# A change to a kernel

A Trainium2 kernel in Tile for eight cores. Each change is traced through the code before it is run; then its result is given, and at the end why.

## The reference

~~~python
import numpy as np
import jax
import jax.numpy as jnp
def _softmax(x, axis=-1):
    return jax.nn.softmax(x, axis=axis)
def _gelu(x):
    return jax.nn.gelu(x, approximate=True)
def _silu(x):
    return jax.nn.silu(x)
def _sigmoid(x):
    return jax.nn.sigmoid(x)
def _layernorm(x, axis=-1, eps=1e-05):
    m = jnp.mean(x, axis=axis, keepdims=True)
    v = jnp.var(x, axis=axis, keepdims=True)
    return (x - m) / jnp.sqrt(v + eps)
def _scatter_add(tgt, idx, src, axis=0):
    return tgt.at[idx].add(src)
def _segment_sum(src, seg, n):
    return jax.ops.segment_sum(src, seg, n)
kernel_name = 'mk_xattn_ffn_d1_seqx_r4_76f07a'
def setup_float32(seed: int=0):
    np.random.seed(seed)
    _w = jnp.asarray
    def _rec_inputs():
        import jax
        import jax.numpy as jnp
        _rk = jax.random.key(0)
        x = 7.22e-05 + 1 * jax.random.normal(jax.random.fold_in(_rk, 1), (4, 1024, 256), jnp.float32)
        _lenS = 1024 - jax.random.randint(jax.random.fold_in(_rk, 7), (4,), 0, max(1, 1024 // 4) + 1, jnp.int32)
        _lenS2 = 77 - jax.random.randint(jax.random.fold_in(_rk, 8), (4,), 0, max(1, 77 // 4) + 1, jnp.int32)
        _ctx_1024P = jax.random.normal(jax.random.fold_in(_rk, 11), (4, 16, 256), jnp.float32)
        _ctx_1024c = jax.random.dirichlet(jax.random.fold_in(_rk, 511), 0.3 * jnp.ones((16,), jnp.float32), (4, 77))
        _ctx_1024t = jnp.einsum('bsk,bkd->bsd', _ctx_1024c, _ctx_1024P)
        _ctx_1024t = _ctx_1024t * jax.lax.rsqrt(jnp.mean(jnp.square(_ctx_1024t)) + 1e-12) * 0.953939
        ctx_1024 = 4.13588e-05 + 0.999923 * (_ctx_1024t + 0.3 * jax.random.normal(jax.random.fold_in(_rk, 611), (4, 77, 256), jnp.float32))
        return (x, ctx_1024)
    x, ctx_1024 = _rec_inputs()
    def _L0_xattn_setup():
        import jax, jax.numpy as jnp
        import numpy as np
        H = 16
        D_MODEL = 256
        D_K = D_MODEL // H
        key = jax.random.key(0)
        ks = jax.random.split(key, 11)
        B, S = (4, 512)
        scale_in = 1.0 / np.sqrt(D_MODEL)
        inp = {'q': jax.random.normal(ks[0], (B, S, D_MODEL), jnp.float32), 'k': jax.random.normal(ks[1], (B, S, D_MODEL), jnp.float32), 'v': jax.random.normal(ks[2], (B, S, D_MODEL), jnp.float32), 'Wq': jax.random.normal(ks[3], (D_MODEL, D_MODEL), jnp.float32) * scale_in, 'bq': jnp.zeros((D_MODEL,), jnp.float32), 'Wk': jax.random.normal(ks[4], (D_MODEL, D_K), jnp.float32) * scale_in, 'bk': jnp.zeros((D_K,), jnp.float32), 'Wv': jax.random.normal(ks[5], (D_MODEL, D_K), jnp.float32) * scale_in, 'bv': jnp.zeros((D_K,), jnp.float32), 'Wo': jax.random.normal(ks[6], (D_MODEL, D_MODEL), jnp.float32) * scale_in, 'bo': jnp.zeros((D_MODEL,), jnp.float32)}
        return inp
    _L0_xattn_all = _L0_xattn_setup()
    _L0_xattn_in = {k: v for k, v in _L0_xattn_all.items() if k in ('Wq', 'bq', 'Wk', 'bk', 'Wv', 'bv', 'Wo', 'bo')}
    del _L0_xattn_all
    def _L0_ffn_setup():
        import jax, jax.numpy as jnp
        import numpy as np
        HIDDEN = 256
        INTER = 1024
        key = jax.random.key(0)
        k1, k2, k3, k4, k5 = jax.random.split(key, 5)
        hidden_states = jax.random.normal(k1, (4, 512, HIDDEN), dtype=jnp.float32)
        W1 = jax.random.normal(k2, (HIDDEN, INTER), dtype=jnp.float32) * (1.0 / np.sqrt(HIDDEN))
        b1 = jax.random.normal(k3, (INTER,), dtype=jnp.float32) * 0.02
        W2 = jax.random.normal(k4, (INTER, HIDDEN), dtype=jnp.float32) * (1.0 / np.sqrt(INTER))
        b2 = jax.random.normal(k5, (HIDDEN,), dtype=jnp.float32) * 0.02
        return {'hidden_states': hidden_states, 'W1': W1, 'b1': b1, 'W2': W2, 'b2': b2}
    _L0_ffn_all = _L0_ffn_setup()
    _L0_ffn_in = {k: v for k, v in _L0_ffn_all.items() if k in ('W1', 'b1', 'W2', 'b2')}
    del _L0_ffn_all
    return {'x': x, 'ctx_1024': ctx_1024, 'L0_xattn_Wq': _L0_xattn_in['Wq'], 'L0_xattn_bq': _L0_xattn_in['bq'], 'L0_xattn_Wk': _L0_xattn_in['Wk'], 'L0_xattn_bk': _L0_xattn_in['bk'], 'L0_xattn_Wv': _L0_xattn_in['Wv'], 'L0_xattn_bv': _L0_xattn_in['bv'], 'L0_xattn_Wo': _L0_xattn_in['Wo'], 'L0_xattn_bo': _L0_xattn_in['bo'], 'L0_ffn_W1': _L0_ffn_in['W1'], 'L0_ffn_b1': _L0_ffn_in['b1'], 'L0_ffn_W2': _L0_ffn_in['W2'], 'L0_ffn_b2': _L0_ffn_in['b2']}
def reference_float32(x, ctx_1024, L0_xattn_Wq, L0_xattn_bq, L0_xattn_Wk, L0_xattn_bk, L0_xattn_Wv, L0_xattn_bv, L0_xattn_Wo, L0_xattn_bo, L0_ffn_W1, L0_ffn_b1, L0_ffn_W2, L0_ffn_b2):
    import jax
    import jax.numpy as jnp
    def _L0_xattn_ref(q, k, v, Wq, bq, Wk, bk, Wv, bv, Wo, bo):
        import jax, jax.numpy as jnp
        import numpy as np
        H = 16
        D_MODEL = 256
        D_K = D_MODEL // H
        B, S, _ = q.shape
        qh = (q @ Wq + bq).reshape(B, S, H, D_K).transpose(0, 2, 1, 3)
        kh = k @ Wk + bk
        vh = v @ Wv + bv
        scores = jnp.einsum('bhqd,bkd->bhqk', qh, kh) / jnp.sqrt(jnp.float32(D_K))
        p = jax.nn.softmax(scores, axis=-1)
        out = jnp.einsum('bhqk,bkd->bhqd', p, vh)
        out = out.transpose(0, 2, 1, 3).reshape(B, S, H * D_K)
        return out @ Wo + bo
    def _L0_ffn_ref(hidden_states, W1, b1, W2, b2):
        import jax, jax.numpy as jnp
        import numpy as np
        HIDDEN = 256
        INTER = 1024
        h = jax.nn.relu(jnp.einsum('bsh,hi->bsi', hidden_states, W1) + b1)
        return jnp.einsum('bsi,ih->bsh', h, W2) + b2
    x = x + _L0_xattn_ref(_layernorm(x, axis=-1), ctx_1024, ctx_1024, L0_xattn_Wq, L0_xattn_bq, L0_xattn_Wk, L0_xattn_bk, L0_xattn_Wv, L0_xattn_bv, L0_xattn_Wo, L0_xattn_bo)
    x = x + _L0_ffn_ref(_layernorm(x, axis=-1), L0_ffn_W1, L0_ffn_b1, L0_ffn_W2, L0_ffn_b2)
    return x
_drawn_inputs = setup_float32
def setup_float32(seed=0):
    import zlib
    import numpy as np
    out = dict(_drawn_inputs(seed))
    spreads = {'L0_xattn_bq': (0.0, 0.326),
     'L0_xattn_bk': (0.0, 0.8),
     'L0_xattn_bv': (0.0, 0.1),
     'L0_xattn_bo': (0.0, 0.1)}
    factors = {'L0_ffn_b1': 5.297, 'L0_ffn_b2': 3.77}
    for name, (base, spread) in spreads.items():
        noise = np.random.default_rng([zlib.crc32(name.encode()), seed]).standard_normal(out[name].shape)
        drawn = base * np.exp(spread * noise) if base else spread * noise
        out[name] = jnp.asarray(drawn.astype(out[name].dtype))
    for name, factor in factors.items():
        out[name] = (out[name] * factor).astype(out[name].dtype)
    return out
def setup_inputs():
    return {k: jnp.asarray(v).astype(jnp.bfloat16) for k, v in setup_float32(0).items()}
def reference(**inputs):
    out = reference_float32(**{k: v.astype(jnp.float32) for k, v in inputs.items()})
    return jax.tree.map(lambda v: v.astype(jnp.bfloat16), out)
~~~

## The kernel

This version passes the check below.

~~~python
from contextlib import ExitStack
from concourse import bass, mybir
from concourse.libnrt import PhysicalAddress, logical_to_physical_core_id, get_dma_mask_from_physical
BF = mybir.dt.bfloat16
F32 = mybir.dt.float32
AF = mybir.ActivationFunctionType
ALU = mybir.AluOpType
ET = mybir.EngineType
D, H, DK, S, NK = 256, 16, 16, 512, 77
GH = 8
CW, NCH = 128, 5
INTER = 1024
EPS = 1e-5
R_MIN, R_MAX = 1e-15, 1e15
NT = 4
KACT = 0
ND = 4
B2TAG = 's'
POOLZ, POOLRS = (), ('a2', 'a3')
EVB = 'AAP'
EVA, EVO, EVF = 'AADA', 'AAAA', 'AAAA'
LATE = (2, 3)
DONE = (0, 1, 2, 3)
ORDER = """
bn_a0 +20 ctx_tp bg_a0 rsL_a0 wkr ctxT0 rsE_a0 ctxT1 +6 k_mm z_a0 bq_tp kbd_d +2 tp_a0 bq_cp v_mm ev_a0 v_ext +2
q_mm0 bn_a1 v_bd b1_tp bg_a1 b1_cp qt0 rsL_a1 bn_a3 rsE_a1 +9 s_mm0_0 z_a1 s_mm0_1 nb1 bg_a3 exp0_0 bn_a2 tp_a1
rs_a3 s_mm0_2 ev_a1 bg_a2 pv0_0 exp0_2 rs_a2 q_mm1 exp0_1 z_a3 qt1 tp_a3 pv0_1 xb1 pv0_2 z_a2 ev_a3 s_mm1_0 rc0
s_mm1_1 xb2 exp1_0 on0 tp_a2 q_mm3 ev_a2 exp1_1 tp_o0 xb0 pv1_0 qt3 s_mm1_2 q_mm2 exp1_2 pv1_1 xb3 s_mm3_0 ev_o0 qt2
pv1_2 s_mm3_1 exp3_0 rc1 b1r s_mm3_2 wo_mm0 on1 exp3_2 s_mm2_0 y1_0 exp3_1 tp_o1 pv3_0 s_mm2_1 bn_f0 ev_o1 pv3_1
pv3_2 exp2_0 s_mm2_2 bg_f0 wo_mm1 rc3 rsL_f0 on3 b2_mm exp2_2 y1_1 rsE_f0 exp2_1 tp_o3 z_f0 pv2_0 bn_f1 ev_o3 tp_f0
pv2_1 b2x pv2_2 wo_mm3 ev_f0 bg_f1 rc2 y1b0 rsL_f1 f1D0 on2 rsE_f1 y1b1 z_f1 tp_o2 f1A0_0 g_cnt ev_o2 tp_f1 f1A0_1
y1_3 ev_f1 g_mm wo_mm2 rlD0 rlA0_7 y1b3 f1A1_0 rlA0_6 f1A1_1 rlA0_5 y1_2 f2A00 rlA0_4 bn_f3 f1D1 y1b2 rlA1_7 rlA1_4
bg_f3 bn_f2 f2A10 rlA1_6 rsL_f3 f2D0 g_tot bg_f2 rlA1_5 rlD1 rsE_f3 rsL_f2 f2A01 f2A11 z_f3 rsE_f2 f2D1 z_f2 yo0
tp_f3 TL tp_f2 yo1 ev_f3 ev_f2 BR f1D3 f1A2_0 rlD3 f1A2_1 f1D2 rlA2_6 rlA2_7 f1A3_0 rlA2_4 rlD2 f1A3_1 rlA2_5 f2A02
rlA3_6 f2A12 rlA3_4 f2D2 rlA3_7 rlA3_5 f2A03 yo2 f2A13 f2D3 yo3
"""
def input_shard_spec():
    return {"x": (("core_a", "core_b"), "hbm", None), "ctx_1024": (("core_a", "core_b"), None, None)}
def chunk_heads(c):
    lo, hi = c * CW, min((c + 1) * CW, GH * NK) - 1
    return lo // NK, hi // NK + 1
class Kernel:
    def __init__(self, tc, ins, out, st):
        self.tc, self.nc, self.ins, self.out = tc, tc.nc, ins, out
        self.const = st.enter_context(tc.sbuf_pool(name="const", bufs=1))
        self.work = st.enter_context(tc.sbuf_pool(name="work", bufs=4))
        self.ps_tp = st.enter_context(tc.psum_pool(name="ps_tp", bufs=2))
        self.ps_mm = st.enter_context(tc.psum_pool(name="ps_mm", bufs=2))
        self.ps_s = st.enter_context(tc.psum_pool(name="ps_s", bufs=3))
        self.ps_o = st.enter_context(tc.psum_pool(name="ps_o", bufs=1))
        self.events = {}
    def ev(self, name, fn, *args):
        self.events[name] = (fn, args)
    def emit(self):
        names = [n for n in ORDER.split() if not n.startswith("+")]
        assert sorted(names) == sorted(self.events), set(names) ^ set(self.events)
        for n in ORDER.split():
            if n.startswith("+"):
                self.warmup(int(n[1:]))
            else:
                fn, args = self.events[n]
                fn(*args)
    def setup(self):
        nc, ins, const = self.nc, self.ins, self.const
        nc.scalar.preload_act_table_set("natural_log_exp_and_others")
        warm = const.tile([128, 128], BF, name="warm")
        self.wps = self.ps_o.tile([128, 512], F32, name="wps", tag="o")
        nc.vector.memset(warm[:], 0.0)
        ctx_sb = const.tile([128, D], BF, name="ctx_sb")
        nc.vector.memset(ctx_sb[64:128, :], 0.0)
        brow = const.tile([32, 128], BF, name="brow")
        nc.vector.memset(brow[:], 0.0)
        bqrow = const.tile([32, 128], BF, name="bqrow")
        nc.vector.memset(bqrow[:], 0.0)
        xv = ins["x"][0].rearrange("(p t) d -> p t d", t=NT)
        self.x = const.tile([128, NT, D], BF, name="x")
        wk = const.tile([128, 2, DK], BF, name="wk")
        wv = const.tile([128, 2, DK], BF, name="wv")
        self.wq = const.tile([128, 2, D], BF, name="wq")
        bkr = const.tile([1, GH, DK], BF, name="bkr")
        bv_bc = const.tile([128, DK], BF, name="bv_bc")
        bo_bc = const.tile([128, D], BF, name="bo_bc")
        self.wo = const.tile([128, 2, D], BF, name="wo")
        self.w1 = const.tile([128, 2, INTER], BF, name="w1")
        self.w2 = const.tile([128, 8, D], BF, name="w2")
        b2_bc = const.tile([128, D], BF, name="b2_bc")
        def cols(name):
            return ins[name].rearrange("(c p) n -> p c n", p=128)
        nc.sync.dma_start(out=self.x[:, 0, :], in_=xv[:, 0, :])
        nc.sync.dma_start(out=ctx_sb[0:NK, :], in_=ins["ctx_1024"][0])
        nc.sync.dma_start(out=wk[:], in_=cols("L0_xattn_Wk"))
        nc.sync.dma_start(out=self.wq[:], in_=cols("L0_xattn_Wq"))
        nc.sync.dma_start(out=bqrow[0:2, :], in_=ins["L0_xattn_bq"].rearrange("(c p) -> c p", p=128))
        nc.sync.dma_start(out=wv[:], in_=cols("L0_xattn_Wv"))
        nc.sync.dma_start(out=bv_bc[:], in_=ins["L0_xattn_bv"][None, :].broadcast_to([128, DK]))
        nc.sync.dma_start(out=self.x[:, 1, :], in_=xv[:, 1, :])
        nc.sync.dma_start(out=self.x[:, 2, :], in_=xv[:, 2, :])
        nc.sync.dma_start(out=self.x[:, 3, :], in_=xv[:, 3, :])
        nc.sync.dma_start(out=self.w2[:], in_=cols("L0_ffn_W2"))
        nc.sync.dma_start(out=b2_bc[:], in_=ins["L0_ffn_b2"][None, :].broadcast_to([128, D]))
        nc.sync.dma_start(out=self.wo[:], in_=cols("L0_xattn_Wo"))
        nc.sync.dma_start(out=bo_bc[:], in_=ins["L0_xattn_bo"][None, :].broadcast_to([128, D]))
        nc.sync.dma_start(out=self.w1[:], in_=cols("L0_ffn_W1"))
        nc.gpsimd.dma_start(out=bkr[:], in_=ins["L0_xattn_bk"][None, None, :].broadcast_to([1, GH, DK]))
        ident = self.ident = const.tile([128, 128], BF, name="ident")
        nc.gpsimd.memset(ident[:], 1.0)
        nc.gpsimd.affine_select(out=ident[:], in_=ident[:], pattern=[[-1, 128]], compare_op=ALU.is_equal,
                                fill=0.0, base=0, channel_multiplier=1)
        self.eps = const.tile([128, 1], F32, name="eps")
        nc.vector.memset(self.eps[:], EPS)
        nc.gpsimd.dma_start(out=brow[0:8, :], in_=ins["L0_ffn_b1"].rearrange("(c p) -> c p", p=128))
        if POOLRS:
            self.mhalf = const.tile([128, 1], F32, name="mhalf")
            nc.gpsimd.memset(self.mhalf[:], -0.5)
        mask1 = const.tile([128, GH], BF, name="mask1")
        nc.gpsimd.memset(mask1[:], 1.0)
        nc.gpsimd.affine_select(out=mask1[:], in_=mask1[:], pattern=[[-16, GH]], compare_op=ALU.is_ge,
                                fill=0.0, base=0, channel_multiplier=1)
        nc.gpsimd.affine_select(out=mask1[:], in_=mask1[:], pattern=[[16, GH]], compare_op=ALU.is_ge,
                                fill=0.0, base=15, channel_multiplier=-1)
        if KACT:
            self.mask1f = const.tile([128, GH], F32, name="mask1f")
            nc.gpsimd.tensor_copy(self.mask1f[:], mask1[:])
        self.ident_ones = const.tile([128, 1], BF, name="ones_col")
        nc.vector.memset(self.ident_ones[:], 1.0)
        ones = const.tile([1, 128], BF, name="ones")
        nc.vector.memset(ones[:], 1.0)
        self.kbd = const.tile([128, NCH * CW], BF, name="kbd")
        nc.vector.memset(self.kbd[:, GH * NK:], 0.0)
        vext = const.tile([128, NCH, DK + 1], BF, name="vext")
        nc.vector.memset(vext[:, :, DK:DK + 1], 1.0)
        mask2 = const.tile([128, NCH, GH], BF, name="mask2")
        nc.gpsimd.memset(mask2[:], 1.0)
        nc.gpsimd.affine_select(out=mask2[:], in_=mask2[:], pattern=[[CW, NCH], [-NK, GH]], compare_op=ALU.is_ge,
                                fill=0.0, base=0, channel_multiplier=1)
        nc.gpsimd.affine_select(out=mask2[:], in_=mask2[:], pattern=[[-CW, NCH], [NK, GH]], compare_op=ALU.is_ge,
                                fill=0.0, base=NK - 1, channel_multiplier=-1)
        self.brow, self.bqrow, self.wk, self.wv, self.bkr, self.ones, self.mask1, self.mask2 = brow, bqrow, wk, wv, bkr, ones, mask1, mask2
        self.vext, self.bv_bc, self.bo_bc, self.b2_bc, self.ctx_sb, self.warm = vext, bv_bc, bo_bc, b2_bc, ctx_sb, warm
    def warmup(self, n):
        for i in range(n):
            self.nc.tensor.matmul(self.wps[:, 0:128], self.warm[:, 0:128], self.warm[:, 0:128], start=True, stop=True)
    def plan_setup(self):
        nc, const = self.nc, self.const
        wkr = const.tile([128, 2, GH, DK], BF, name="wkr")
        ctxT = const.tile([128, 2, 3, NK], BF, name="ctxT")
        ctxTf = ctxT[:].rearrange("p c r k -> p c (r k)")
        kbdv = self.kbd[:, 0:GH * NK].rearrange("p (h k) -> p h k", k=NK)
        bcol = self.bcol = const.tile([128, 32], F32, name="bcol")
        self.vbd = const.tile([128, NCH, GH, DK + 1], BF, name="vbd")
        self.xb = const.tile([128, NT, D], BF, name="xb")
        self.nb1 = const.tile([128, ND], F32, name="nb1")
        b1r = const.tile([128, ND, 128], BF, name="b1r")
        self.b2x = const.tile([128, D], F32, name="b2x")
        d = {}
        def ctx_tp():
            d["cps"] = self.ps_tp.tile([128, 2, 128], BF, name="cps", tag="tp")
            for c in range(2):
                nc.tensor.transpose(d["cps"][:, c, :], self.ctx_sb[:, c * 128:(c + 1) * 128], self.ident[:])
        def k_mm():
            kps = d["kps"] = self.ps_mm.tile([128, NK], F32, name="kps", tag="mm")
            for c in range(2):
                nc.tensor.matmul(kps[:], wkr[:, c].rearrange("p r d -> p (r d)"), ctxTf[:, c, 0:NK],
                                 start=(c == 0), stop=False)
            nc.tensor.matmul(kps[:], self.bkr[:].rearrange("a r d -> a (r d)"), self.ones[:, 0:NK], start=False, stop=True)
        def kbd_part(h0, h1):
            nc.vector.tensor_tensor(
                out=kbdv[:, h0:h1, :], in0=d["kps"][:].unsqueeze(1).broadcast_to([128, h1 - h0, NK]),
                in1=self.mask1[:, h0:h1].unsqueeze(2).broadcast_to([128, h1 - h0, NK]), op=ALU.mult)
        bqcol = self.bqcol = const.tile([128, 32], F32, name="bqcol")
        def brow_tp(src, name):
            d[name] = self.ps_tp.tile([128, 32], BF, name=name, tag="tp")
            nc.tensor.transpose(d[name][:], src[:], self.ident[0:32, 0:32])
        def v_mm():
            vps = d["vps"] = self.ps_mm.tile([128, NCH, DK], F32, name="vps", tag="mm")
            for ch in range(NCH):
                off = (ch * CW) % NK
                for c in range(2):
                    nc.tensor.matmul(vps[:, ch, :], ctxTf[:, c, off:off + CW], self.wv[:, c, :],
                                     start=(c == 0), stop=(c == 1))
        def v_ext():
            nc.vector.tensor_tensor(out=self.vext[:, :, 0:DK], in0=d["vps"][:],
                                    in1=self.bv_bc[:].unsqueeze(1).broadcast_to([128, NCH, DK]), op=ALU.add)
        def v_bd():
            nc.gpsimd.tensor_tensor(
                out=self.vbd[:], in0=self.vext[:].unsqueeze(2).broadcast_to([128, NCH, GH, DK + 1]),
                in1=self.mask2[:].unsqueeze(3).broadcast_to([128, NCH, GH, DK + 1]), op=ALU.mult)
        def xb(t):
            nc.gpsimd.tensor_tensor(out=self.xb[:, t, :], in0=self.x[:, t, :], in1=self.bo_bc[:], op=ALU.add)
        def b2_mm():
            d["b2"] = getattr(self, "ps_" + B2TAG).tile([128, D], F32, name="b2ps", tag=B2TAG)
            for m in range(ND):
                nc.tensor.matmul(d["b2"][:], b1r[:, m, :], self.w2[:, m, :], start=(m == 0), stop=(m == ND - 1))
        def kbd_act(h):
            nc.scalar.activation(out=kbdv[:, h, :], in_=d["kps"][:], func=AF.Copy, scale=self.mask1f[:, h:h + 1])
        ev = self.ev
        ev("wkr", lambda: nc.vector.tensor_copy(wkr[:], self.wk[:].unsqueeze(2).broadcast_to([128, 2, GH, DK])))
        ev("ctx_tp", ctx_tp)
        ev("ctxT0", lambda: nc.scalar.copy(out=ctxT[:, :, 0], in_=d["cps"][:, :, 0:NK]))
        ev("ctxT1", lambda: nc.scalar.copy(out=ctxT[:, :, 1:3], in_=ctxT[:, :, 0:1].broadcast_to([128, 2, 2, NK])))
        ev("k_mm", k_mm)
        ev("kbd_d", kbd_part, 0, GH - KACT)
        for h in range(GH - KACT, GH):
            ev(f"kbd_a{h}", kbd_act, h)
        ev("bq_tp", brow_tp, self.bqrow, "bqps")
        copy = {"A": nc.scalar.copy, "D": nc.vector.tensor_copy}
        ev("bq_cp", lambda: copy[EVB[0]](out=bqcol[:], in_=d["bqps"][:]))
        ev("b1_tp", brow_tp, self.brow, "bps")
        ev("b1_cp", lambda: copy[EVB[1]](out=bcol[:], in_=d["bps"][:]))
        ev("v_mm", v_mm)
        ev("v_ext", v_ext)
        ev("v_bd", v_bd)
        for t in range(NT):
            ev(f"xb{t}", xb, t)
        ev("nb1", lambda: nc.gpsimd.tensor_scalar(out=self.nb1[:], in0=bcol[:, 0:ND], scalar1=-1.0, scalar2=None, op0=ALU.mult))
        ev("b1r", lambda: {"P": nc.gpsimd.tensor_copy, **copy}[EVB[2]](out=b1r[:], in_=bcol[:, 0:ND].unsqueeze(2).broadcast_to([128, ND, 128])))
        ev("b2_mm", b2_mm)
        ev("b2x", lambda: nc.vector.tensor_tensor(out=self.b2x[:], in0=d["b2"][:], in1=self.b2_bc[:], op=ALU.add))
    def plan_tile(self, t):
        nc, work, ev = self.nc, self.work, self.ev
        d = {}
        def ln(name, src, zpool):
            stats = work.tile([128, 6], F32, name=f"st_{name}", tag="st")
            mv = work.tile([128, 2], F32, name=f"mv_{name}", tag="mv")
            rstd = work.tile([128, 1], F32, name=f"rs_{name}", tag="rs")
            z = work.tile([128, D], BF, name=f"z_{name}", tag="z")
            def rs_pool():
                nc.gpsimd.tensor_tensor(out=rstd[:], in0=mv[:, 1:2], in1=self.eps[:], op=ALU.add)
                nc.gpsimd.tensor_tensor(out=rstd[:], in0=rstd[:], in1=self.mhalf[:], op=ALU.pow)
            ev(f"bn_{name}", lambda: nc.vector.bn_stats(out=stats[:], in_=src()))
            ev(f"bg_{name}", lambda: nc.vector.bn_aggr(out=mv[:], in_=stats[:]))
            if name in POOLRS:
                ev(f"rs_{name}", rs_pool)
            else:
                ev(f"rsL_{name}", lambda: nc.scalar.activation(out=rstd[:], in_=mv[:, 1:2], func=AF.Ln,
                                                               bias=self.eps[:, 0:1], scale=1.0))
                ev(f"rsE_{name}", lambda: nc.scalar.activation(out=rstd[:], in_=rstd[:], func=AF.Exp, scale=-0.5))
            eng = nc.gpsimd if zpool else nc.vector
            ev(f"z_{name}", lambda: eng.tensor_scalar(out=z[:], in0=src(), scalar1=mv[:, 0:1], scalar2=rstd[:],
                                                      op0=ALU.subtract, op1=ALU.mult))
            return z
        def transposed(src, name, eng):
            dst = self.z2t[:, t] if name[0] == "f" else work.tile([128, 2, 128], BF, name=f"t_{name}", tag=f"t{name[0]}")[:]
            def tp():
                d[name] = self.ps_tp.tile([128, 2, 128], BF, name=f"tp_{name}", tag="tp")
                for c in range(2):
                    nc.tensor.transpose(d[name][:, c, :], src[:, c * 128:(c + 1) * 128], self.ident[:])
            def evac():
                if eng == "A":
                    nc.scalar.copy(out=dst, in_=d[name][:])
                else:
                    nc.vector.tensor_copy(dst, d[name][:])
            ev(f"tp_{name}", tp)
            ev(f"ev_{name}", evac)
            return dst
        z1 = ln(f"a{t}", lambda: self.x[:, t, :], f"a{t}" in POOLZ)
        zt = transposed(z1, f"a{t}", EVA[t])
        qt = work.tile([128, 2, 128], BF, name=f"qt{t}", tag="qt")
        pt = work.tile([128, 2 * NCH, 128], BF, name=f"pt{t}", tag="pt")
        on = work.tile([128, D], BF, name=f"on{t}", tag="on")
        y1 = work.tile([128, D], BF, name=f"y1_{t}", tag="y1")
        y1b = self.y1b[:, t, :]
        ht = work.tile([128, 8, 128], BF, name=f"ht{t}", tag="ht")
        def q_mm():
            d["q"] = self.ps_mm.tile([128, 2, 128], F32, name=f"qps{t}", tag="mm")
            for m in range(2):
                for c in range(2):
                    nc.tensor.matmul(d["q"][:, m, :], self.wq[:, c, m * 128:(m + 1) * 128], zt[:, c, :],
                                     start=(c == 0), stop=(c == 1))
        ev(f"q_mm{t}", q_mm)
        ev(f"qt{t}", lambda: nc.vector.tensor_tensor(
            out=qt[:], in0=d["q"][:], in1=self.bqcol[:, 0:2].unsqueeze(2).broadcast_to([128, 2, 128]), op=ALU.add))
        def s_mm(i0, n):
            d["s", i0] = self.ps_s.tile([128, 4, 128], F32, name=f"s{t}_{i0}", tag="s")
            for j in range(n):
                m, ch = divmod(i0 + j, NCH)
                nc.tensor.matmul(d["s", i0][:, j, :], self.kbd[:, ch * CW:(ch + 1) * CW], qt[:, m, :], start=True, stop=True)
        def s_exp(i0, n):
            nc.scalar.activation(out=pt[:, i0:i0 + n, :], in_=d["s", i0][:, 0:n, :], func=AF.Exp, scale=0.25)
        def pv(i0, n):
            if i0 == 0:
                d["o"] = self.ps_o.tile([128, H, DK + 1], F32, name=f"o{t}", tag="o")
            for i in range(i0, i0 + n):
                m, ch = divmod(i, NCH)
                h0, h1 = chunk_heads(ch)
                nc.tensor.matmul(d["o"][:, m * GH + h0:m * GH + h1, :], pt[:, i, :], self.vbd[:, ch, h0:h1, :],
                                 start=(i == 0), stop=(i == 2 * NCH - 1), skip_group_check=True)
        for j, (i0, n) in enumerate(((0, 4), (4, 4), (8, 2))):
            ev(f"s_mm{t}_{j}", s_mm, i0, n)
            ev(f"exp{t}_{j}", s_exp, i0, n)
            ev(f"pv{t}_{j}", pv, i0, n)
        r = self.r[:, t, :]
        ev(f"rc{t}", lambda: nc.vector.reciprocal(out=r, in_=d["o"][:, :, DK]))
        ev(f"on{t}", lambda: nc.vector.tensor_tensor(
            out=on[:].rearrange("p (h d) -> p h d", d=DK), in0=d["o"][:, :, 0:DK],
            in1=r.unsqueeze(2).broadcast_to([128, H, DK]), op=ALU.mult))
        ot = transposed(on, f"o{t}", EVO[t])
        def wo_mm():
            d["y"] = self.ps_mm.tile([128, D], F32, name=f"yps{t}", tag="mm")
            for c in range(2):
                nc.tensor.matmul(d["y"][:], ot[:, c, :], self.wo[:, c, :], start=(c == 0), stop=(c == 1))
        ev(f"wo_mm{t}", wo_mm)
        ev(f"y1_{t}", lambda: nc.vector.tensor_tensor(out=y1[:], in0=d["y"][:], in1=self.xb[:, t, :], op=ALU.add))
        ev(f"y1b{t}", lambda: nc.gpsimd.tensor_tensor(out=y1b, in0=y1[:], in1=self.b2x[:], op=ALU.add))
        z2 = ln(f"f{t}", lambda: y1[:], False)
        z2t = transposed(z2, f"f{t}", EVF[t])
        def f1_mm(m0, ms):
            if (m0,) not in d:
                d[(m0,)] = self.ps_s.tile([128, 4, 128], F32, name=f"h{t}_{m0}", tag="s")
            for m in ms:
                for c in range(2):
                    nc.tensor.matmul(d[(m0,)][:, m - m0, :], self.w1[:, c, m * 128:(m + 1) * 128], z2t[:, c, :],
                                     start=(c == 0), stop=(c == 1))
        def relu_act(m):
            nc.scalar.activation(out=ht[:, m, :], in_=d[(4,)][:, m - 4, :], func=AF.Relu, bias=self.bcol[:, m:m + 1], scale=1.0)
        def relu_dve(m0, ma, mb):
            nc.vector.tensor_tensor(out=ht[:, ma:mb, :], in0=d[(m0,)][:, ma - m0:mb - m0, :],
                                    in1=self.nb1[:, ma:mb].unsqueeze(2).broadcast_to([128, mb - ma, 128]), op=ALU.max)
        def f2_mm(ms):
            if "f" not in d:
                d["f"] = self.ps_mm.tile([128, D], F32, name=f"fps{t}", tag="mm")
                d["n"] = 0
            for m in ms:
                d["n"] += 1
                nc.tensor.matmul(d["f"][:], ht[:, m, :], self.w2[:, m, :], start=(d["n"] == 1), stop=(d["n"] == 8))
        ev(f"f1A{t}_0", f1_mm, 4, (7, 6))
        ev(f"f1A{t}_1", f1_mm, 4, (5, 4))
        ev(f"f1D{t}", f1_mm, 0, (0, 1, 2, 3))
        for m in range(ND, 8):
            ev(f"rlA{t}_{m}", relu_act, m)
        if ND > 4:
            ev(f"rlE{t}", relu_dve, 4, 4, ND)
        ev(f"rlD{t}", relu_dve, 0, 0, 4)
        ev(f"f2A0{t}", f2_mm, (7, 6))
        ev(f"f2A1{t}", f2_mm, (5, 4))
        ev(f"f2D{t}", f2_mm, (0, 1, 2, 3))
        ev(f"yo{t}", lambda: nc.vector.tensor_tensor(out=self.yo[:, t, :], in0=d["f"][:], in1=y1b, op=ALU.add))
    def plan_guard(self):
        nc, const = self.nc, self.const
        n = NT * H
        ok = const.tile([128, n], F32, name="ok")
        cnt = const.tile([128, 1], F32, name="cnt")
        cntb = const.tile([128, 1], BF, name="cntb")
        self.total = const.tile([1, 1], mybir.dt.int32, name="total")
        d = {}
        def count():
            r = self.r[:].rearrange("p t h -> p (t h)")
            nc.vector.tensor_scalar(out=ok[:], in0=r, scalar1=R_MIN, scalar2=None, op0=ALU.is_ge)
            nc.vector.scalar_tensor_tensor(out=ok[:], in0=r, scalar=R_MAX, in1=ok[:], op0=ALU.is_le, op1=ALU.mult,
                                           accum_out=cnt[:])
            nc.vector.tensor_copy(cntb[:], cnt[:])
        def total():
            d["n"] = self.ps_tp.tile([1, 2], F32, name="nps", tag="tp")
            nc.tensor.matmul(d["n"][:, 0:1], cntb[:], self.ident_ones[:], start=True, stop=True)
        def load():
            d["good"] = nc.values_load(self.total[0:1, 0:1], min_val=0, max_val=128 * n,
                                       skip_runtime_bounds_check_because="a count of 128 * n flags")
        def branch():
            with self.tc.If(d["good"] < 128 * n):
                self.bank = self.ps_o.tile([128, 512], F32, name="gbank", tag="o")
                self.tbank = self.ps_tp.tile([128, 2, 128], BF, name="gtbank", tag="tp")
                with self.tc.For_i(0, NT, 1) as t:
                    self.safe_attention(t)
                if len(LATE) < NT:
                    with self.tc.For_i(0, NT - len(LATE), 1) as t:
                        self.safe_ffn(t)
        self.ev("g_cnt", count)
        self.ev("g_mm", total)
        self.ev("g_tot", lambda: nc.vector.tensor_copy(self.total[:], d["n"][:, 0:1]))
        self.ev("TL", load)
        self.ev("BR", branch)
    def ln_now(self, src, z):
        nc, work = self.nc, self.work
        stats = work.tile([128, 6], F32, name="gst", tag="gst", bufs=1)
        mv = work.tile([128, 2], F32, name="gmv", tag="gmv", bufs=1)
        rstd = work.tile([128, 1], F32, name="grs", tag="grs", bufs=1)
        nc.vector.bn_stats(out=stats[:], in_=src)
        nc.vector.bn_aggr(out=mv[:], in_=stats[:])
        nc.scalar.activation(out=rstd[:], in_=mv[:, 1:2], func=AF.Ln, bias=self.eps[:, 0:1], scale=1.0)
        nc.scalar.activation(out=rstd[:], in_=rstd[:], func=AF.Exp, scale=-0.5)
        nc.vector.tensor_scalar(out=z, in0=src, scalar1=mv[:, 0:1], scalar2=rstd[:], op0=ALU.subtract, op1=ALU.mult)
    def tp_now(self, src, dst):
        nc = self.nc
        tp = self.tbank
        for c in range(2):
            nc.tensor.transpose(tp[:, c, :], src[:, c * 128:(c + 1) * 128], self.ident[:])
        nc.scalar.copy(out=dst, in_=tp[:])
    def safe_attention(self, t):
        nc, work = self.nc, self.work
        def wt(shape, dt, name):
            return work.tile(shape, dt, name=name, tag=name, bufs=1)
        z = wt([128, D], BF, "gz")
        self.ln_now(self.x[:, bass.ds(t, 1), :].rearrange("p o d -> p (o d)"), z[:])
        zt = wt([128, 2, 128], BF, "gzt")
        self.tp_now(z, zt[:])
        qps = self.bank[:, 0:D].rearrange("p (m r) -> p m r", m=2)
        for m in range(2):
            for c in range(2):
                nc.tensor.matmul(qps[:, m, :], self.wq[:, c, m * 128:(m + 1) * 128], zt[:, c, :],
                                 start=(c == 0), stop=(c == 1))
        qt = wt([128, 2, 128], BF, "gqt")
        nc.vector.tensor_tensor(out=qt[:], in0=qps, in1=self.bqcol[:, 0:2].unsqueeze(2).broadcast_to([128, 2, 128]),
                                op=ALU.add)
        p = wt([128, 2, NCH * CW], BF, "gp")
        nc.vector.memset(p[:, :, GH * NK:], 0.0)
        sc = wt([128, 6, NK], F32, "gsc")
        mx = wt([128, H], F32, "gmx")
        for m in range(2):
            for h0, h1 in ((0, 6), (6, GH)):
                n = h1 - h0
                sps = self.bank[:, 0:n * NK].rearrange("p (h k) -> p h k", k=NK)
                nc.tensor.matmul(self.bank[:, 0:n * NK], qt[:, m, :], self.kbd[:, h0 * NK:h1 * NK],
                                 start=True, stop=True)
                mxs = mx[:, m * GH + h0:m * GH + h1]
                nc.vector.tensor_reduce(out=mxs, in_=sps, op=ALU.max, axis=mybir.AxisListType.X)
                nc.vector.tensor_tensor(out=sc[:, 0:n, :], in0=sps, in1=mxs.unsqueeze(2).broadcast_to([128, n, NK]),
                                        op=ALU.subtract)
                nc.scalar.activation(out=p[:, m, h0 * NK:h1 * NK], in_=sc[:, 0:n, :].rearrange("p h k -> p (h k)"),
                                     func=AF.Exp, scale=0.25)
        pt = wt([128, 2 * NCH, 128], BF, "gpt")
        for i in range(2 * NCH):
            m, ch = divmod(i, NCH)
            tp = self.tbank[:, i % 2, :]
            nc.tensor.transpose(tp, p[:, m, ch * CW:(ch + 1) * CW], self.ident[:])
            nc.scalar.copy(out=pt[:, i, :], in_=tp)
        ops = self.bank[:, 0:H * (DK + 1)].rearrange("p (h e) -> p h e", e=DK + 1)
        for i in range(2 * NCH):
            m, ch = divmod(i, NCH)
            h0, h1 = chunk_heads(ch)
            nc.tensor.matmul(ops[:, m * GH + h0:m * GH + h1, :], pt[:, i, :], self.vbd[:, ch, h0:h1, :],
                             start=(i == 0), stop=(i == 2 * NCH - 1), skip_group_check=True)
        r = wt([128, H], F32, "gr")
        on = wt([128, D], BF, "gon")
        nc.vector.reciprocal(out=r[:], in_=ops[:, :, DK])
        nc.vector.tensor_tensor(out=on[:].rearrange("p (h d) -> p h d", d=DK), in0=ops[:, :, 0:DK],
                                in1=r[:].unsqueeze(2).broadcast_to([128, H, DK]), op=ALU.mult)
        ot = wt([128, 2, 128], BF, "got")
        self.tp_now(on, ot[:])
        yps = self.bank[:, 0:D]
        for c in range(2):
            nc.tensor.matmul(yps, ot[:, c, :], self.wo[:, c, :], start=(c == 0), stop=(c == 1))
        y1 = wt([128, D], BF, "gy1")
        nc.vector.tensor_tensor(out=y1[:], in0=yps, in1=self.xb[:, bass.ds(t, 1), :].rearrange("p o d -> p (o d)"), op=ALU.add)
        nc.vector.tensor_tensor(out=self.y1b[:, bass.ds(t, 1), :].rearrange("p o d -> p (o d)"), in0=y1[:], in1=self.b2x[:], op=ALU.add)
        z2 = wt([128, D], BF, "gz2")
        self.ln_now(y1[:], z2[:])
        z2t = wt([128, 2, 128], BF, "gz2ta")
        self.tp_now(z2, z2t[:])
        nc.gpsimd.tensor_copy(self.z2t[:, bass.ds(t, 1)].rearrange("p o c r -> p (o c) r"), z2t[:])
    def safe_ffn(self, t):
        nc, work = self.nc, self.work
        z2t = work.tile([128, 2, 128], BF, name="gz2t", tag="gz2t", bufs=1)
        nc.vector.tensor_copy(z2t[:], self.z2t[:, bass.ds(t, 1)].rearrange("p o c r -> p (o c) r"))
        ht = work.tile([128, 8, 128], BF, name="ght", tag="ght", bufs=1)
        for m0 in (0, 4):
            hps = self.bank[:].rearrange("p (m r) -> p m r", m=4)
            for m in range(m0, m0 + 4):
                for c in range(2):
                    nc.tensor.matmul(hps[:, m - m0, :], self.w1[:, c, m * 128:(m + 1) * 128], z2t[:, c, :],
                                     start=(c == 0), stop=(c == 1))
            nd = max(0, min(4, ND - m0))
            nc.vector.tensor_tensor(out=ht[:, m0:m0 + nd, :], in0=hps[:, 0:nd, :],
                                    in1=self.nb1[:, m0:m0 + nd].unsqueeze(2).broadcast_to([128, nd, 128]), op=ALU.max) if nd else None
            for m in range(m0 + nd, m0 + 4):
                nc.scalar.activation(out=ht[:, m, :], in_=hps[:, m - m0, :], func=AF.Relu, bias=self.bcol[:, m:m + 1], scale=1.0)
        fps = self.bank[:, 0:D]
        for m in range(8):
            nc.tensor.matmul(fps, ht[:, m, :], self.w2[:, m, :], start=(m == 0), stop=(m == 7))
        nc.vector.tensor_tensor(out=self.yo[:, bass.ds(t, 1), :].rearrange("p o d -> p (o d)"), in0=fps,
                                in1=self.y1b[:, bass.ds(t, 1), :].rearrange("p o d -> p (o d)")[:], op=ALU.add)
    def run(self):
        tc, nc, const = self.tc, self.nc, self.const
        yo = self.yo = const.tile([128, NT, D], BF, name="yo")
        land = [const.tile([128, 8, D], BF, name=f"land{t}") for t in range(NT)]
        self.y1b = const.tile([128, NT, D], F32, name="y1b")
        self.z2t = const.tile([128, NT, 2, 128], BF, name="z2t")
        self.r = const.tile([128, NT, H], F32, name="r")
        with tc.manual_schedule():
            self.setup()
            self.plan_setup()
            for t in range(NT):
                self.plan_tile(t)
            self.plan_guard()
            self.emit()
        ov = self.out.rearrange("b (e p t) d -> t p (b e) d", e=2, t=NT)
        with tc.collective(replica_groups=[list(range(8))], shared_outs=[l[:] for l in land], sems=NT) as cc:
            for arm in tc.SwitchCoreId([ET.Pool, ET.SP], n=512):
                rank = arm.logical % 8
                base = arm.logical - rank
                dphys = logical_to_physical_core_id(base, arm.node_id_4, trn_type="TRN2")
                pa = PhysicalAddress.from_phys(dphys, node_id=arm.node_id_4)
                if rank == 0:
                    cc.wait_entry_barrier(synchronizes=[l[:] for l in land])
                    tot = 0
                    for r in range(1, 8):
                        ph = logical_to_physical_core_id(base + r, arm.node_id_4, trn_type="TRN2")
                        tot += bin(get_dma_mask_from_physical(ph, dphys)).count("1")
                    def own(t):
                        nc.sync.dma_start(out=ov[t][:, 0, :], in_=yo[:, t, :])
                    for i, t in enumerate(DONE):
                        if i < NT - 1:
                            own(t)
                        if i == NT - 2:
                            own(DONE[-1])
                        cc.wait_inc(cc.sems[t], tot, acquire=[land[t][:]])
                        nc.sync.dma_start(out=ov[t][:, 1:8, :], in_=land[t][:, 1:8])
                else:
                    mask = get_dma_mask_from_physical(arm.pa.phys, dphys)
                    for t in DONE:
                        cc.remote_dma(land[t][:, rank], yo[:, t, :], remote_sem=cc.sems[t], pid=pa.pnc,
                                      routing_id=pa.rid, dma_engine_mask=mask)
def kernel(tc, ins, outs):
    with ExitStack() as st:
        Kernel(tc, ins, outs[0], st).run()
~~~

## The check

Each version is built for the chip and then run in the instruction-level simulator with its race detector on. The run must end, and the outputs must be finite and agree with the reference within bounds. A version can fail by a data race, a semaphore race, a deadlock, NaN or inf, wrong values, a read of memory that it has not written, or a refusal by the build. The simulator fills memory that was never written with NaN and refuses most reads of bytes that still belong to an earlier tile. Tile gives a tile its slot at its first write; tiles of one tag take their slots in the order in which the code first writes them, while other ready work may be reordered; a deadlock over slots is found when the kernel is built. The race detector takes semaphore waits and drains, with what follows from them, as order. Queue order serves between TensorE's matmuls and transposes, except in the row-tile case below; on another engine it does not order a compute instruction's write after an earlier compute instruction's read, whatever the distance. It also counts as data races, when nothing orders them, two engines on one PSUM bank and 32-partition quadrant, reads included; two matmuls from different row tiles of one tiling mode into one bank and quadrant; and two Pool instructions in which different Q7 cores both read or both write the same 16 partitions, the cores being counted from each operand's start partition. A wait on an engine's compute instruction covers its earlier compute instructions. Most reads of SBUF or PSUM bytes last written under another tensor's name are refused, padding included.

## Change 1, to the kernel above

~~~diff
--- before.py
+++ after.py
@@ -121,7 +121,7 @@
         if KACT:
             self.mask1f = const.tile([128, GH], F32, name="mask1f")
             nc.gpsimd.tensor_copy(self.mask1f[:], mask1[:])
-        self.ident_ones = const.tile([128, 1], BF, name="ones_col")
+        self.ident_ones = const.tile([128, 1], F32, name="ones_col")
         nc.vector.memset(self.ident_ones[:], 1.0)
         ones = const.tile([1, 128], BF, name="ones")
         nc.vector.memset(ones[:], 1.0)
@@ -290,7 +290,7 @@
             ev(f"exp{t}_{j}", s_exp, i0, n)
             ev(f"pv{t}_{j}", pv, i0, n)
         r = self.r[:, t, :]
-        ev(f"rc{t}", lambda: nc.vector.reciprocal(out=r, in_=d["o"][:, :, DK]))
+        ev(f"rc{t}", lambda: nc.scalar.copy(out=r, in_=d["o"][:, :, DK]))
         ev(f"on{t}", lambda: nc.vector.tensor_tensor(
             out=on[:].rearrange("p (h d) -> p h d", d=DK), in0=d["o"][:, :, 0:DK],
             in1=r.unsqueeze(2).broadcast_to([128, H, DK]), op=ALU.mult))
@@ -348,10 +348,9 @@
             nc.vector.tensor_scalar(out=ok[:], in0=r, scalar1=R_MIN, scalar2=None, op0=ALU.is_ge)
             nc.vector.scalar_tensor_tensor(out=ok[:], in0=r, scalar=R_MAX, in1=ok[:], op0=ALU.is_le, op1=ALU.mult,
                                            accum_out=cnt[:])
-            nc.vector.tensor_copy(cntb[:], cnt[:])
         def total():
             d["n"] = self.ps_tp.tile([1, 2], F32, name="nps", tag="tp")
-            nc.tensor.matmul(d["n"][:, 0:1], cntb[:], self.ident_ones[:], start=True, stop=True)
+            nc.tensor.matmul(d["n"][:, 0:1], cnt[:], self.ident_ones[:], start=True, stop=True)
         def load():
             d["good"] = nc.values_load(self.total[0:1, 0:1], min_val=0, max_val=128 * n,
                                        skip_runtime_bounds_check_because="a count of 128 * n flags")
~~~

### Trace

1. Hunk 1: `ident_ones`, const tile "ones_col", [128, 1], goes from BF to F32; still filled by `nc.vector.memset(self.ident_ones[:], 1.0)`.
Hunk 2: event `rc{t}` moves from VectorE `reciprocal` to `nc.scalar.copy`; it reads column DK of the PSUM tile `o{t}` (tag "o", bufs 1) and writes `self.r[:, t, :]`, [128, 16] F32.
Hunk 3: the copy `cnt` to `cntb` goes; the guard matmul takes `cnt` (F32, [128, 1]) and writes `nps`, [1, 2] F32, tag "tp".

2. Hunk 1 dtype. Who else reads `ident_ones`? Only `total()`. Both operands of that matmul are now F32, so the dtypes agree. An F32 matmul is a legal form that loads its own weights. Shapes: stationary [128, 1] and moving [128, 1] give [1, 1], which fits `d["n"][:, 0:1]`. The tile's data grows by two bytes per partition.

3. Hunk 3 values. `cnt` is written by `accum_out=cnt[:]` in `g_cnt`, which the ORDER puts before `g_mm`. It holds at most 64 per partition, and 128 of them sum to at most 8192, exact in F32. `g_tot` then converts it into the int32 `total`. `cntb` is still declared, but nothing writes or reads it now; a tile takes its slot only at its first write, so no read of unwritten bytes comes from it. The wait of `g_mm` now stands on the VectorE instruction that produces `cnt`, an access the dependency tracking sees.

4. Hunk 2 ordering. The accesses to `o{t}` are: PE writes in `pv`, the ScalarE read in `rc`, the VectorE read in `on`. Could ScalarE and VectorE read the one bank at the same time? `on{t}` takes `in1=r.unsqueeze(2)...`, so it waits for the ScalarE write of `r`, which ends the first read. The PE writes precede `rc` by a tracked read-after-write.
For the next tile, `pv1_0` first writes `o1` in the single slot. In the ORDER, `rc0` and `on0` come before `pv1_0`, `rc1` and `on1` before `pv3_0`, `rc3` and `on3` before `pv2_0`. The slot is released after both readers, so no bank conflict remains.

5. Does ScalarE's queue make a cycle? `rc0` sits after `ev_a3` and before `exp1_0`; it needs `pv0_2`, which needs `exp0_2` and, through PE order, `pv0_1` and `exp0_1`, all earlier on ScalarE. `rc1` comes after `exp3_0` and needs `pv1_2`, written earlier and resting on `exp1_2`. `rc2`, near the end, needs `pv2_2` and earlier exponentials. Every dependency points backwards in the ORDER, so there is no cycle. `AF.Copy` needs no different table, since copy is in every set.

6. What does `r` hold now? The last column of `vext` is 1.0 (`nc.vector.memset(vext[:, :, DK:DK + 1], 1.0)`), masked per head into `vbd`. So `o[:, :, DK]` is the sum of 77 exponentials, the softmax denominator L. Before the change `r` was 1/L; now it is L itself. Does the consumer change to a divide? `on{t}` is diff context and keeps `op=ALU.mult`. It therefore computes (sum of p·v)·L, where the reference needs (sum of p·v)/L. The result is larger by L squared. With scores near zero L is about 77, making the factor about 5900; larger scores raise it.

7. Is there a later line that normalises? `ev_o` transposes `on`, `wo_mm` multiplies by Wo, and `y1` adds `xb`. There is no division on that path. The following layer norm rescales only the FFN input; `y1b = y1 + b2x` carries the oversized residual straight into `yo`.

8. Could the guard rescue it? The flags test `r >= R_MIN` and `r <= R_MAX`, 1e-15 and 1e15. These bounds are reciprocals of one another, so L passes whenever 1/L did. With ordinary L the count is 8192, `d["good"] < 128 * n` is false and `safe_attention`, with its own reciprocal, is skipped. All four tiles keep the bad product.

9. Is it NaN or inf instead? L around 1e2 to 1e4 leaves `on` around 1e4 to 1e8, well inside bf16 and F32 range; the variance in `bn_f` also stays finite, and `Ln` then `Exp` of it is finite.

10. Weighing: the dtype edits, the engine move and the dropped copy each close. The missing reciprocal is certain on every schedule and reaches every output row as finite numbers. The forecast is wrong values, with a build refusal over the F32 matmul a remote alternative.

Verdict before the run: it gives wrong values (chance of passing: 2 in 100).

### Result

The version gave wrong values.

~~~text
AssertionError: relative error 1.311936e+07 > 2e-2
assert 13119356.37005351 < 0.02
~~~

## Trying a fix

Step 6 of the trace found it: `rc{t}` now copies the denominator while `on{t}` still multiplies, hence the printed relative error 1.311936e+07 against 2e-2. A repair must supply 1/L in `r`; ScalarE can do so with `Ln` then `Exp`, keeping the engine move.

~~~diff
--- before.py
+++ after.py
@@ -291,5 +291,8 @@
             ev(f"pv{t}_{j}", pv, i0, n)
         r = self.r[:, t, :]
-        ev(f"rc{t}", lambda: nc.scalar.copy(out=r, in_=d["o"][:, :, DK]))
+        def rc():
+            nc.scalar.activation(out=r, in_=d["o"][:, :, DK], func=AF.Ln)
+            nc.scalar.activation(out=r, in_=r, func=AF.Exp, scale=-1.0)
+        ev(f"rc{t}", rc)
         ev(f"on{t}", lambda: nc.vector.tensor_tensor(
             out=on[:].rearrange("p (h d) -> p h d", d=DK), in0=d["o"][:, :, 0:DK],
~~~

`Exp` of minus `Ln` of L gives 1/L in F32, so the multiply and the guard's bounds fit again. Both functions belong to the preloaded table set, and the in-place pair is the form `rsL` and `rsE` already use. `on{t}` waits for the `Exp`, which follows the only ScalarE read of the bank. No tile is added. The remaining risks are table error, small beside bf16 rounding, and a fault in the F32 guard matmul that the large error hid. Chance of passing: 90 in 100.

The patched version passed the check.

The pass confirms that `Ln` then `Exp` gives `on{t}` the 1/L it multiplies by, and that hunks 1 and 3 work together with hunk 2 so patched; it proves no hunk alone, nor the guard's branch, and the patched version was not run on a chip. The patch cures the fault and keeps `rc{t}` on ScalarE, but gives up the single instruction for two. Restoring `nc.vector.reciprocal` there would mend the arithmetic too, at the cost of the engine move.

## Why change 1 failed

The rule comes from the code: a multiply needs 1/L, so the producer of `r` and the `op=ALU.mult` of `on{t}` must agree. Before the change `nc.vector.reciprocal` supplied that value. The guard tests only the size of `r`, not whether it holds L or 1/L, so it gave no protection. A chip would compute the same wrong product.

The trace in hindsight. Step 6 decided it, and the findings of steps 7 and 8, no later division and a guard that accepts L, hold as well.

Step 5 has one false phrase, "`rc2`, near the end": in `ORDER` it stands between `bg_f1` and `y1b0`, with every `f1` and `f2` matmul still to come. Its no-cycle conclusion is unaffected. Step 7 has one false phrase too, "`ev_o` transposes `on`": `tp_o{t}` transposes it, and `ev_o{t}` copies the result out of PSUM. Neither divides, so its conclusion stands.

The results settle step 10's remote doubt: the F32 guard matmul was built and run, and the patched version passes with it. The failing run also makes step 8's untaken branch likely, since a taken one would have replaced the bad attention. Step 9's ranges were estimates; a finite reported error agrees with them.

To carry over. When a change replaces the instruction that produces an intermediate, such as a reciprocal by a copy, check that each consumer still applies the matching operation, and whether a range guard with reciprocal bounds can tell L from 1/L.
